# A change to a kernel

A Trainium2 kernel in Tile for eight cores. Each change is traced through the code before it is run; then its result is given, and at the end why.

## The inputs

From the reference program:

~~~python
kernel_name = 'mk_xattn_ffn_d1_seqx_r4_360664'
~~~

The reference program's inputs, by name, type and shape, before any split over the cores:

~~~text
x: bfloat16 [4, 512, 512]
ctx_1024: bfloat16 [4, 512, 256]
L0_xattn_Wq: bfloat16 [512, 512]
L0_xattn_bq: bfloat16 [512]
L0_xattn_Wk: bfloat16 [256, 512]
L0_xattn_bk: bfloat16 [512]
L0_xattn_Wv: bfloat16 [256, 512]
L0_xattn_bv: bfloat16 [512]
L0_xattn_Wkv_dca: bfloat16 [256, 1024]
L0_xattn_bkv_dca: bfloat16 [1024]
L0_xattn_qn_w: bfloat16 [32]
L0_xattn_qn_b: bfloat16 [32]
L0_xattn_kn_w: bfloat16 [32]
L0_xattn_kn_b: bfloat16 [32]
L0_xattn_kn_dca_w: bfloat16 [32]
L0_xattn_kn_dca_b: bfloat16 [32]
L0_xattn_Wo: bfloat16 [512, 512]
L0_xattn_bo: bfloat16 [512]
L0_ffn_Wr: bfloat16 [512, 7]
L0_ffn_br: bfloat16 [7]
L0_ffn_gate_bias: bfloat16 [7]
L0_ffn_Wup: bfloat16 [7, 512, 512]
L0_ffn_bup: bfloat16 [7, 512]
L0_ffn_Wgate: bfloat16 [7, 512, 512]
L0_ffn_bgate: bfloat16 [7, 512]
L0_ffn_Wdown: bfloat16 [7, 512, 512]
L0_ffn_bdown: bfloat16 [7, 512]
L0_ffn_Wsu: bfloat16 [512, 512]
L0_ffn_bsu: bfloat16 [512]
L0_ffn_Wsg: bfloat16 [512, 512]
L0_ffn_bsg: bfloat16 [512]
L0_ffn_Wsd: bfloat16 [512, 512]
L0_ffn_bsd: bfloat16 [512]
~~~

## The kernel

This version passes the check below.

~~~python
import contextlib
import numpy as np
import ml_dtypes
import concourse.bass as bass
from concourse.libnrt import PhysicalAddress, TRN2_NUM_CORES_PER_NODE, get_dma_mask_from_physical, logical_to_physical_core_id
import concourse.tile as tile
from concourse import mybir
BF = mybir.dt.bfloat16
F32 = mybir.dt.float32
AF = mybir.ActivationFunctionType
OP = mybir.AluOpType
AX = mybir.AxisListType
C_ID, C_CEN, C_B, C_EARLY, C_MASK, C_TRI, C_ONE, C_IOTA, C_END = 0, 128, 256, 260, 260, 262, 390, 518, 646
def input_shard_spec():
    return {
        "x": (("core_a", "core_b"), "hbm", None),
        "ctx_1024": (("core_a", "core_b"), None, None),
    }
def _consts():
    p = np.arange(128)
    t = np.zeros((128, C_END), np.float32)
    t[:, C_ID:C_ID + 128] = np.eye(128)
    same = (p[:, None] // 32) == (p[None, :] // 32)
    t[:, C_CEN:C_CEN + 128] = np.eye(128) - same / 32.0
    t[:, C_TRI:C_TRI + 128] = p[:, None] <= p[None, :]
    t[:, C_ONE:C_ONE + 128] = 1.0
    t[:, C_IOTA:C_IOTA + 128] = p[None, :] + 1
    for h in range(4):
        t[:, C_B + h] = (p // 32 == h) / 32.0
    t[:, C_MASK] = p < 112
    t[:, C_MASK + 1] = p >= 112
    return t.astype(ml_dtypes.bfloat16)
def kernel(tc, ins, outs):
    nc = tc.nc
    out = outs[0]
    cst_d = nc.inline_tensor(_consts(), name="cst_tab")
    W = {k: _ap(ins["L0_xattn_" + k]) for k in ("Wq", "bq", "Wk", "bk", "Wv", "bv", "Wkv_dca", "bkv_dca",
                                          "qn_w", "qn_b", "kn_w", "kn_dca_w", "Wo", "bo")}
    F = {k: _ap(ins["L0_ffn_" + k]) for k in ("Wr", "br", "gate_bias", "Wup", "bup", "Wgate", "bgate", "Wdown",
                                         "bdown", "Wsu", "bsu", "Wsg", "bsg", "Wsd", "bsd")}
    with (
        tc.sbuf_pool(name="wts", bufs=1) as wp,
        tc.sbuf_pool(name="acts", bufs=1) as ap,
        tc.sbuf_pool(name="work", bufs=3) as kp,
        tc.psum_pool(name="ps", bufs=1) as pp,
    ):
        pre = tc.sbuf_pool(name="pre", bufs=1)
        pq = pre.__enter__()
        def big(dt=F32):
            return pp.tile([128, 2, 512], dt, name="big", tag="big", bufs=2)
        def one(shape=(128, 512), dt=F32, tag="one"):
            return pp.tile(list(shape), dt, name="one", tag=tag, bufs=4 if tag == "one" else 2)
        ubuf = [ap.tile([128, 4, 128], BF, name=f"ub{i}") for i in range(2)]
        sbuf = [ap.tile([128, 4, 128], BF, name=f"sb{i}") for i in range(2)]
        wz = ap.tile([128, 512], BF, name="wz")
        nc.vector.memset(wz[:], 0.0)
        wps = one()
        for _ in range(10):
            nc.tensor.matmul(wps[:], wz[:, 0:128], wz[:], start=True, stop=True)
        x_sb = ap.tile([128, 2, 512], BF, name="x_sb")
        y_sb = pq.tile([128, 4, 256], BF, name="y_sb")
        cst = wp.tile([128, C_EARLY], BF, name="cst")
        cst2 = wp.tile([128, C_END - C_EARLY], BF, name="cst2")
        wkv = wp.tile([128, 2, 1024], BF, name="wkv")
        wd = wp.tile([128, 2, 1024], BF, name="wd")
        wq = wp.tile([128, 4, 512], BF, name="wq")
        wo = wp.tile([128, 4, 512], BF, name="wo")
        rows = wp.tile([12, 128], BF, name="rows")
        rows2 = wp.tile([12, 128], BF, name="rows2")
        frows = wp.tile([64, 128], BF, name="frows")
        bd = wp.tile([8, 512], BF, name="bd")
        bo_row = wp.tile([1, 512], BF, name="bo_row")
        wr = wp.tile([128, 4, 16], BF, name="wr")
        rbr = wp.tile([2, 16], BF, name="rbr")
        kt = lambda a: a.rearrange("(k p) d -> p k d", p=128)
        bk_v = W["bk"].rearrange("(g hh two d) -> two g hh d", g=2, hh=4, two=2)
        bv_v = W["bv"].rearrange("(g hh two d) -> two g hh d", g=2, hh=4, two=2)
        nc.vector.memset(wr[:], 0.0)
        nc.vector.memset(rbr[:], 0.0)
        nc.vector.memset(rbr[0:1, 15:16], -3.0e38)
        big_loads = []
        def load(eng, out_ap, in_ap, behind=3):
            d = eng.dma_start(out=out_ap, in_=in_ap)
            if len(big_loads) >= behind:
                dep(tc, d, big_loads[-behind], True)
            big_loads.append(d)
        load(nc.sync, x_sb[:], x_rows(ins["x"]), 9)
        load(nc.scalar, cst[:], cst_d[:, 0:C_EARLY], 9)
        load(nc.sync, y_sb[:], kt(ins["ctx_1024"][0]), 9)
        for i in range(2):
            nc.gpsimd.dma_start(out=rows[4 + 2 * i:6 + 2 * i, :].rearrange("g (hh d) -> g hh d", hh=4),
                                in_=(bk_v, bv_v)[i][0])
        nc.gpsimd.dma_start(out=rows[8:12, :], in_=W["bkv_dca"][0:512].rearrange("(g p) -> g p", p=128))
        nc.gpsimd.dma_start(out=rows[0:4, :], in_=W["bq"].rearrange("(g p) -> g p", p=128))
        load(nc.scalar, wkv[:, :, 0:512], kt(W["Wk"]), 9)
        load(nc.sync, wq[:, :, 0:256], kt(W["Wq"][:, 0:256]), 9)
        load(nc.scalar, wd[:, :, 0:512], kt(W["Wkv_dca"][:, 0:512]), 9)
        nc.scalar.preload_act_table_set("natural_log_exp_and_others")
        for i, b in ((8, "qn_b"), (9, "kn_w"), (10, "kn_dca_w"), (11, "qn_w")):
            nc.gpsimd.dma_start(out=rows2[i:i + 1, :].rearrange("a (r d) -> a r d", r=4),
                                in_=W[b].unsqueeze(0).unsqueeze(0).to_broadcast([1, 4, 32]))
        load(nc.sync, wkv[:, :, 512:1024], kt(W["Wv"]), 9)
        load(nc.sync, wd[:, :, 512:1024], kt(W["Wkv_dca"][:, 512:1024]), 5)
        load(nc.sync, wq[:, :, 256:512], kt(W["Wq"][:, 256:512]), 4)
        load(nc.sync, cst2[:], cst_d[:, C_EARLY:C_END], 4)
        load(nc.sync, wo[:], kt(W["Wo"]), 4)
        small = []
        def later(out_ap, in_ap):
            small.append((out_ap, in_ap))
        for i, v in enumerate((bk_v, bv_v)):
            later(rows2[2 * i:2 * i + 2, :].rearrange("g (hh d) -> g hh d", hh=4), v[1])
        later(rows2[4:8, :], W["bkv_dca"][512:1024].rearrange("(g p) -> g p", p=128))
        later(bo_row[:], W["bo"].unsqueeze(0))
        later(wr[:, :, 0:7], F["Wr"].rearrange("(k p) e -> p k e", p=128))
        for o, b in ((0, "br"), (8, "br")):
            later(rbr[0:1, o:o + 7], F[b].unsqueeze(0))
        later(rbr[1:2, 8:15], F["gate_bias"].unsqueeze(0))
        later(frows[0:28, :], F["bup"].rearrange("e (g p) -> (e g) p", p=128))
        later(frows[28:32, :], F["bsu"].rearrange("(g p) -> g p", p=128))
        later(frows[32:60, :], F["bgate"].rearrange("e (g p) -> (e g) p", p=128))
        later(frows[60:64, :], F["bsg"].rearrange("(g p) -> g p", p=128))
        later(bd[0:7, :], F["bdown"][:, :])
        later(bd[7:8, :], F["bsd"].unsqueeze(0))
        def smalls(n):
            for _ in range(n):
                if small:
                    o, i = small.pop(0)
                    nc.gpsimd.dma_start(out=o, in_=i)
        smalls(3)
        wall = [wp.tile([128, 8, 4, 512], BF, name=f"wall{j}") for j in range(3)]
        wu, wg, wdn = [[w[:, (e + 7) % 8] for e in range(8)] for w in wall]
        names = [("Wsu", "Wsg", "Wsd", 7)] + [("Wup", "Wgate", "Wdown", e) for e in range(7)]
        for cols in ((0, 1), (2,)):
            for nms in names:
                e = nms[3]
                for j in cols:
                    load(nc.sync, wall[j][:, e], kt(F[nms[j]] if e == 7 else F[nms[j]][e]))
                    smalls(2)
        ident = cst[:, C_ID:C_ID + 128]
        cen = cst[:, C_CEN:C_CEN + 128]
        tri = cst2[:, C_TRI - C_EARLY:C_TRI - C_EARLY + 128]
        ones = cst2[:, C_ONE - C_EARLY:C_ONE - C_EARLY + 128]
        iota = cst2[:, C_IOTA - C_EARLY:C_IOTA - C_EARLY + 128]
        cmask = cst2[:, C_MASK - C_EARLY:C_MASK - C_EARLY + 2]
        eps = wp.tile([128, 3], F32, name="eps")
        nc.vector.memset(eps[:, 0:1], 1e-5)
        nc.vector.memset(eps[:, 1:2], 1e-6)
        nc.vector.memset(eps[:, 2:3], -1.0)
        prob = ap.tile([128, 2, 8], F32, name="prob")
        pb = ap.tile([128, 2, 8], BF, name="pb")
        nc.vector.memset(prob[:], 1.0)
        nc.vector.memset(pb[:], 1.0)
        v012 = ap.tile([128, 3, 16, 33], BF, name="v012")
        v3 = ap.tile([128, 16, 2, 33], BF, name="v3")
        nc.vector.memset(v012[:, :, :, 32:33], 1.0)
        def ln_stats(src, eps_ap, out2):
            st = kp.tile([128, 6], F32, name="st")
            nc.vector.bn_stats(out=st[:], in_=src)
            nc.vector.bn_aggr(out=out2[:, 0:2], in_=st[:])
            nc.scalar.activation(out=out2[:, 2:3], in_=out2[:, 1:2], func=AF.Ln, bias=eps_ap)
            return nc.scalar.activation(out=out2[:, 3:4], in_=out2[:, 2:3], func=AF.Exp, scale=-0.5)
        yt = pq.tile([128, 2, 512], BF, name="yt")
        xnt = pq.tile([128, 4, 256], BF, name="xnt")
        s4s = []
        for t in range(2):
            s4 = kp.tile([128, 4], F32, name="s4")
            ln_done = ln_stats(x_sb[:, t, :], eps[:, 0:1], s4)
            s4s.append(s4)
        for k in range(2):
            ps = one((128, 512), BF)
            for t in range(4):
                nc.tensor.transpose(ps[:, t * 128:(t + 1) * 128], y_sb[:, t, k * 128:(k + 1) * 128], ident)
            (nc.vector.tensor_copy if k else nc.scalar.copy)(out=yt[:, k, :], in_=ps[:])
        for t in range(2):
            s4 = s4s[t]
            xn = kp.tile([128, 512], BF, name="xn")
            ap_ins = nc.vector.tensor_scalar(out=xn[:], in0=x_sb[:, t, :], scalar1=s4[:, 0:1], scalar2=s4[:, 3:4],
                                             op0=OP.subtract, op1=OP.mult)
            ps = one((128, 4, 128), BF)
            for k in range(4):
                nc.tensor.transpose(ps[:, k, :], xn[:, k * 128:(k + 1) * 128], ident)
            (nc.scalar.copy if t else nc.vector.tensor_copy)(out=xnt[:, :, t * 128:(t + 1) * 128], in_=ps[:])
        rt = wp.tile([128, 12], F32, name="rt")
        ps = one((128, 12), BF)
        nc.tensor.transpose(ps[:], rows[:], ident[0:12, 0:12])
        nc.vector.tensor_copy(out=rt[:], in_=ps[:])
        bk_m = [rt[:, 4 + g:5 + g] for g in range(4)]
        wkv_h = wkv[:].rearrange("p k (h two d) -> p k h two d", two=2, d=32)
        wk = pq.tile([128, 2, 512], BF, name="wk")
        with tc.issue_after(ln_done.ins):
            for half in range(2):
                (nc.vector.tensor_copy if half else nc.scalar.copy)(
                    out=wk[:, :, half * 256:(half + 1) * 256].rearrange("p k (h d) -> p k h d", d=32),
                    in_=wkv_h[:, :, half * 8:(half + 1) * 8, 0, :])
        raw = pq.tile([128, 4, 768], BF, name="raw")
        ckq = pq.tile([128, 4, 768], BF, name="ckq")
        sq = pq.tile([128, 4, 768], BF, name="sq")
        kT = ap.tile([128, 4, 512], BF, name="kT")
        qT = ap.tile([128, 4, 256], BF, name="qT")
        psr = {}
        def raw_k(g):
            psr["k", g] = ps = one()
            for k in range(2):
                nc.tensor.matmul(ps[:, 0:496], wk[:, k, g * 128:(g + 1) * 128], yt[:, k, 0:496], start=(k == 0),
                                 stop=(k == 1))
        def raw_k_out(g):
            nc.scalar.activation(out=raw[:, g, 0:496], in_=psr["k", g][:, 0:496], func=AF.Identity, bias=bk_m[g])
        def raw_q(g):
            psr["q", g] = ps = one((128, 256))
            for k in range(4):
                nc.tensor.matmul(ps[:], wq[:, k, g * 128:(g + 1) * 128], xnt[:, k, :], start=(k == 0), stop=(k == 3))
        def raw_q_out(g):
            nc.vector.tensor_scalar(out=raw[:, g, 512:768], in0=psr["q", g][:], scalar1=rt[:, g:g + 1], scalar2=None,
                                    op0=OP.add)
        def raw_dca():
            ps = one((128, 4, 16))
            for g in range(4):
                for k in range(2):
                    nc.tensor.matmul(ps[:, g, :], wd[:, k, g * 128:(g + 1) * 128], yt[:, k, 496:512],
                                     start=(k == 0), stop=(k == 1))
            nc.vector.tensor_tensor(out=raw[:, :, 496:512], in0=ps[:],
                                    in1=rt[:, 8:12].unsqueeze(2).to_broadcast([128, 4, 16]), op=OP.add)
        def two_parts(early):
            if early:
                b = big()
                return b, b[:, 0, :], b[:, 1, 0:256]
            return None, one()[:], one((128, 256))[:]
        def fill(dst, n):
            for _ in range(n):
                nc.tensor.matmul(dst, wz[:, 0:128], wz[:, 0:512], start=True, stop=True)
        def fill_on(dst, n):
            for _ in range(n):
                nc.tensor.matmul(dst, wz[:, 0:128], wz[:, 0:512], start=False, stop=False, skip_group_check=True)
        def center(g, early, n=0):
            psr["c", g] = b, pk, pv = two_parts(early)
            fill(pk, n)
            nc.tensor.matmul(pk, cen, raw[:, g, 0:512], start=True, stop=True)
            nc.tensor.matmul(pv, cen, raw[:, g, 512:768], start=True, stop=True)
        def center_out(g, eng):
            b, pk, pv = psr["c", g]
            copy = nc.scalar.copy if eng == "act" else nc.vector.tensor_copy
            if b is not None:
                copy(out=ckq[:, g, :], in_=b[:].rearrange("p a n -> p (a n)")[:, 0:768])
            else:
                copy(out=ckq[:, g, 0:512], in_=pk)
                copy(out=ckq[:, g, 512:768], in_=pv)
        def square(g, eng):
            eng.tensor_mul(out=sq[:, g, :], in0=ckq[:, g, :], in1=ckq[:, g, :])
        rstd = [pq.tile([128, 6, 128], BF, name=f"rstd{g}") for g in range(4)]
        last_spread = [None]
        def inv_std(g, early):
            st = one((128, 6, 4))
            for i in range(6):
                nc.tensor.matmul(st[:, i, :], sq[:, g, i * 128:(i + 1) * 128], cst[:, C_B:C_B + 4], start=True,
                                 stop=True)
            lnv = kp.tile([128, 6, 4], F32, name="lnv")
            nc.scalar.activation(out=lnv[:], in_=st[:], func=AF.Ln, bias=eps[:, 1:2])
            dst = rstd[g][:].rearrange("p i (h d) -> p (i h) d", h=4)
            if early:
                nc.scalar.activation(out=dst, in_=lnv[:].rearrange("p i h -> p (i h)").unsqueeze(2).to_broadcast(
                    [128, 24, 32]), func=AF.Exp, scale=-0.5)
                return
            r = kp.tile([128, 6, 4], BF, name="r")
            nc.scalar.activation(out=r[:], in_=lnv[:], func=AF.Exp, scale=-0.5)
            last_spread[0] = nc.gpsimd.tensor_copy(
                out=dst, in_=r[:].rearrange("p i h -> p (i h)").unsqueeze(2).to_broadcast([128, 24, 32]))
        rt2 = wp.tile([128, 12], F32, name="rt2")
        bvt = wp.tile([128, 4], F32, name="bvt")
        cmf = wp.tile([128, 2], F32, name="cmf")
        def vectors2():
            ps = one((128, 12), BF)
            nc.tensor.transpose(ps[:], rows2[:], ident[0:12, 0:12])
            nc.vector.tensor_copy(out=rt2[:], in_=ps[:])
            nc.gpsimd.tensor_add(out=bvt[:], in0=rt2[:, 0:4], in1=rt2[:, 4:8])
            nc.gpsimd.tensor_copy(out=wr[:, :, 8:15], in_=wr[:, :, 0:7])
            nc.gpsimd.tensor_copy(out=cmf[:], in_=cmask)
            nc.gpsimd.tensor_copy(out=v3[:, :, :, 32], in_=cmask.unsqueeze(1).to_broadcast([128, 16, 2]))
        def expand(g, early, n=0):
            psr["e", g] = _, pk, pv = two_parts(early)
            fill(pk, n)
            for i in (4, 5, 0, 1, 2, 3):
                dst = pk[:, i * 128:(i + 1) * 128] if i < 4 else pv[:, (i - 4) * 128:(i - 3) * 128]
                nc.tensor.matmul(dst, rstd[g][:, i, :], ident, start=True, stop=True)
        def normed(g):
            _, pk, pv = psr["e", g]
            nc.vector.scalar_tensor_tensor(out=qT[:, g, :], in0=pv, scalar=rt2[:, 11:12], in1=ckq[:, g, 512:768],
                                           op0=OP.mult, op1=OP.mult)
            nc.vector.tensor_scalar(out=qT[:, g, :], in0=qT[:, g, :], scalar1=rt2[:, 8:9], scalar2=None, op0=OP.add)
            for lo, hi, w in ((0, 496, 9), (496, 512, 10)):
                nc.vector.scalar_tensor_tensor(out=kT[:, g, lo:hi], in0=pk[:, lo:hi], scalar=rt2[:, w:w + 1],
                                               in1=ckq[:, g, lo:hi], op0=OP.mult, op1=OP.mult)
        def value(t, half, act):
            ps = one((128, 8, 32))
            hs = slice(8 * half, 8 * half + 8)
            for k in range(2):
                rhs = wkv_h[:, k, hs, 1, :] if t < 4 else wd[:, k, 512 + 256 * half:768 + 256 * half]
                nc.tensor.matmul(ps[:], yt[:, k, min(t, 3) * 128:min(t, 3) * 128 + 128], rhs, start=(k == 0),
                                 stop=(k == 1))
            if t < 3:
                (nc.scalar.copy if act else nc.vector.tensor_copy)(out=v012[:, t, hs, 0:32], in_=ps[:])
            elif act:
                nc.scalar.mul(out=v3[:, hs, t - 3, 0:32], in_=ps[:], mul=cmf[:, t - 3:t - 2])
            else:
                nc.vector.tensor_scalar(out=v3[:, hs, t - 3, 0:32], in0=ps[:], scalar1=cmf[:, t - 3:t - 2],
                                        scalar2=None, op0=OP.mult)
        x1 = ap.tile([128, 2, 512], F32, name="x1")
        xn2 = ap.tile([128, 2, 512], BF, name="xn2")
        xt2 = ap.tile([128, 4, 256], BF, name="xt2")
        mask = ap.tile([128, 2, 8], BF, name="mask")
        probT = ap.tile([8, 256], BF, name="probT")
        posm = ap.tile([128, 2, 8], F32, name="posm")
        cnt = ap.tile([128, 8], mybir.dt.int32, name="cnt")
        lall = ap.tile([128, 2, 4, 8], F32, name="lall")
        ctxt = ap.tile([128, 2, 4, 128], BF, name="ctxt")
        pos, tms, pas = {}, {}, {}
        def scores(t, g, pr):
            s = big()
            pt = kp.tile([128, 2, 512], BF, name="pt")
            for kt in range(4):
                for j in range(2):
                    b = 32 * (2 * pr + j)
                    nc.tensor.matmul(s[:, j, kt * 128:(kt + 1) * 128], kT[b:b + 32, g, kt * 128:(kt + 1) * 128],
                                     qT[b:b + 32, g, t * 128:(t + 1) * 128], start=True, stop=True)
            nc.scalar.activation(out=pt[:], in_=s[:], func=AF.Exp, scale=float(32 ** -0.5))
            return pt
        def weigh(t, g, pr, pt):
            if pr == 0:
                pos[t, g] = one()
            po = pos[t, g]
            for j in range(2):
                hh = 2 * pr + j
                h = 4 * g + hh
                nc.tensor.matmul(po[:, 66 * hh:66 * hh + 66], pt[:, j, 384:512], v3[:, h].rearrange("p m d -> p (m d)"), start=True, stop=False)
                for kt in range(3):
                    nc.tensor.matmul(po[:, 66 * hh:66 * hh + 33], pt[:, j, kt * 128:(kt + 1) * 128],
                                     v012[:, kt, h, :], start=False, stop=(kt == 2))
            if pr == 0:
                return
            pov = po[:, 0:264].rearrange("p (h m d) -> p h m d", h=4, m=2)
            rl = kp.tile([128, 4, 2], F32, name="rl")
            nc.vector.reciprocal(out=rl[:].unsqueeze(3), in_=pov[:, :, :, 32:33])
            tm = kp.tile([128, 2, 4, 32], BF, name="tm")
            nc.vector.tensor_tensor(out=tm[:].rearrange("p m h d -> p h m d"), in0=pov[:, :, :, 0:32],
                                    in1=rl[:].unsqueeze(3).to_broadcast([128, 4, 2, 32]), op=OP.mult)
            nc.vector.tensor_copy(out=lall[:, t, g, :].rearrange("p (h m) -> p h m", m=2).unsqueeze(3),
                                  in_=pov[:, :, :, 32:33])
            tms[t, g] = tm
        def residual(t):
            pas[t] = one()
            nc.tensor.matmul(pas[t][:], ident, x_sb[:, t, :], start=True, stop=False)
            nc.tensor.matmul(pas[t][:], ones[0:1, :], bo_row[:], start=False, stop=False)
        def context(t, g):
            po = pos[t, g]
            for m in range(2):
                nc.tensor.matmul(po[:, 264:392], tms[t, g][:, m].rearrange("p h d -> p (h d)"), ident,
                                 start=(m == 0), stop=(m == 1))
            nc.vector.tensor_scalar(out=ctxt[:, t, g, :], in0=po[:, 264:392], scalar1=bvt[:, g:g + 1], scalar2=None,
                                    op0=OP.add)
        def project(t, g):
            nc.tensor.matmul(pas[t][:], ctxt[:, t, g, :], wo[:, g, :], start=False, stop=(g == 3))
        s4n = {}
        def norm2_stats(t):
            s4n[t] = s4 = kp.tile([128, 5], F32, name="s5")
            ln_stats(pas[t][:], eps[:, 0:1], s4)
        def norm2_out(t, both):
            pa, s4 = pas[t], s4n[t]
            for half in range(1 if both else 2):
                hs = slice(half * 256, (half + 1) * 256)
                nc.vector.tensor_scalar(out=xn2[:, t, hs], in0=pa[:, hs], scalar1=s4[:, 0:1],
                                        scalar2=s4[:, 3:4], op0=OP.subtract, op1=OP.mult)
            if both:
                nm = kp.tile([128, 2], F32, name="nm")
                nc.vector.tensor_scalar(out=nm[:, 0:1], in0=s4[:, 0:1], scalar1=-1.0, scalar2=None, op0=OP.mult)
                nc.scalar.mul(out=nm[:, 1:2], in_=nm[:, 0:1], mul=s4[:, 3:4])
                nc.scalar.activation(out=xn2[:, t, 256:512], in_=pa[:, 256:512], func=AF.Identity, bias=nm[:, 1:2],
                                     scale=s4[:, 3:4])
        def norm2(t):
            norm2_stats(t)
            norm2_out(t, t == 1)
        def keep(t):
            (nc.scalar.copy if t else nc.vector.tensor_copy)(out=x1[:, t, :], in_=pas[t][:])
        def norm2_t(t, tag="one"):
            ps = one((128, 4, 128), BF, tag)
            for k in range(4):
                nc.tensor.transpose(ps[:, k, :], xn2[:, t, k * 128:(k + 1) * 128], ident)
            nc.vector.tensor_copy(out=xt2[:, :, t * 128:(t + 1) * 128], in_=ps[:])
        lok = ap.tile([128, 1], BF, name="lok")
        def in_range():
            for b in ubuf + sbuf:
                with tc.issue_after(last_spread[0].ins):
                    nc.gpsimd.memset(b[:], 0.0)
            lr = lall[:].rearrange("p t g h -> p (t g h)")
            ge = kp.tile([128, 64], F32, name="ge")
            le = kp.tile([128, 64], F32, name="le")
            nc.gpsimd.tensor_scalar(out=ge[:], in0=lr, scalar1=1e-15, scalar2=None, op0=OP.is_ge)
            nc.gpsimd.tensor_scalar(out=le[:], in0=lr, scalar1=1e15, scalar2=None, op0=OP.is_le)
            nc.gpsimd.tensor_mul(out=ge[:], in0=ge[:], in1=le[:])
            nc.vector.tensor_reduce(out=lok[:], in_=ge[:], axis=AX.X, op=OP.min)
        rt_ps, rt_gt = {}, {}
        def logits(t, tag="one"):
            pgc = one((128, 40), F32, tag)
            pg = pgc[:, 0:16]
            rt_ps[t] = pgc[:, 16:40].rearrange("p (a e) -> p a e", a=3)
            nc.tensor.matmul(pg, ones[0:2, :], rbr[:], start=True, stop=False)
            for k in range(4):
                nc.tensor.matmul(pg, xt2[:, k, t * 128:(t + 1) * 128], wr[:, k, :], start=False, stop=(k == 3))
            gt = kp.tile([128, 16], F32, name="gt")
            m8 = kp.tile([128, 8], F32, name="m8")
            nc.vector.tensor_copy(out=gt[:], in_=pg)
            nc.vector.max(out=m8[:], in_=gt[:, 8:16])
            nc.vector.tensor_scalar(out=mask[:, t, :], in0=gt[:, 8:16], scalar1=m8[:, 1:2], scalar2=None, op0=OP.is_ge)
            rt_gt[t] = gt, m8
        def selected(t):
            gt, m8 = rt_gt[t]
            mk = kp.tile([128, 8], F32, name="mk")
            zz = kp.tile([128, 8], F32, name="zz")
            sm = kp.tile([128, 3], F32, name="sm")
            nc.vector.tensor_scalar(out=mk[:], in0=gt[:, 8:16], scalar1=m8[:, 1:2], scalar2=1.0, op0=OP.is_ge,
                                    op1=OP.subtract)
            nc.vector.scalar_tensor_tensor(out=zz[:], in0=mk[:], scalar=1e30, in1=gt[:, 0:8], op0=OP.mult, op1=OP.add)
            nc.vector.reduce_max(out=sm[:, 2:3], in_=zz[:], axis=AX.X, negate=True)
            ex = nc.scalar.activation(out=zz[:], in_=zz[:], func=AF.Exp, bias=sm[:, 2:3], accum_out=sm[:, 0:1])
            rt_gt[t] = zz, sm
            return ex
        def shares(t):
            zz, sm = rt_gt[t]
            nc.gpsimd.tensor_tensor(out=sm[:, 1:2], in0=sm[:, 0:1], in1=eps[:, 2:3], op=OP.pow)
            nc.gpsimd.tensor_scalar(out=prob[:, t, 0:7], in0=zz[:, 0:7], scalar1=sm[:, 1:2], scalar2=None, op0=OP.mult)
            nc.gpsimd.tensor_copy(out=pb[:, t, 0:7], in_=prob[:, t, 0:7])
        def counts(t):
            pcs = rt_ps[t]
            if t == 0:
                nc.tensor.matmul(pcs[:, 0, :], tri, mask[:, 0, :], start=True, stop=True)
            else:
                nc.tensor.matmul(pcs[:, 2, 7:8], ones, lok[:], start=True, stop=True)
                nc.tensor.matmul(pcs[:, 2, 0:7], ones, mask[:, 0, 0:7], start=True, stop=False)
                nc.tensor.matmul(pcs[:, 2, 0:7], ones, mask[:, 1, 0:7], start=False, stop=True)
                nc.tensor.matmul(pcs[:, 1, :], ones, mask[:, 0, :], start=True, stop=False)
                nc.tensor.matmul(pcs[:, 1, :], tri, mask[:, 1, :], start=False, stop=True)
                nc.vector.tensor_scalar(out=cnt[:, 0:7], in0=pcs[:, 2, 0:7], scalar1=1.0, scalar2=128.0, op0=OP.max,
                                        op1=OP.min)
                okc = kp.tile([128, 1], F32, name="okc")
                nc.vector.reduce_max(out=okc[:], in_=pcs[:, 2, 0:7], axis=AX.X)
                last_cnt[0] = nc.vector.scalar_tensor_tensor(out=cnt[:, 7:8], in0=okc[:], scalar=128.0,
                                                             in1=pcs[:, 2, 7:8], op0=OP.is_le, op1=OP.mult)
            nc.vector.tensor_tensor(out=posm[:, t, :], in0=pcs[:, t, :], in1=mask[:, t, :], op=OP.mult)
        def router(t):
            logits(t)
            counts(t)
            ex = selected(t)
            shares(t)
            return ex
        def router_t(t):
            ps = one((8, 128), BF)
            nc.tensor.transpose(ps[:], pb[:, t, :], ident)
            nc.vector.tensor_copy(out=probT[:, t * 128:(t + 1) * 128], in_=ps[:])
        us = ap.tile([128, 2, 4, 128], BF, name="us")
        gs = ap.tile([128, 4, 256], BF, name="gs")
        last_cnt = [None]
        pus = {}
        def up0(t, lo=0, hi=4):
            if lo == 0:
                pus[t] = one((128, 4, 128))
            for i in range(lo, hi):
                for k in range(4):
                    nc.tensor.matmul(pus[t][:, i, :], wu[0][:, k, i * 128:(i + 1) * 128],
                                     xt2[:, k, t * 128:(t + 1) * 128], start=(k == 0), stop=(k == 3))
        def up0_out(t, lo=0, hi=4):
            for i in range(lo, hi):
                nc.scalar.activation(out=us[:, t, i, :], in_=pus[t][:, i, :], func=AF.Identity,
                                     bias=frt[:, 28 + i:29 + i])
        phs = {}
        def gate0(t):
            phs[t] = one((128, 4, 128))
            for i in range(4):
                for k in range(4):
                    nc.tensor.matmul(phs[t][:, i, :], wg[0][:, k, i * 128:(i + 1) * 128], us[:, t, k, :],
                                     start=(k == 0), stop=(k == 3))
        def gate0_out(t):
            sl = kp.tile([128, 4, 128], BF, name="sl0")
            for i in range(4):
                nc.scalar.activation(out=sl[:, i, :], in_=phs[t][:, i, :], func=AF.Silu, bias=frt[:, 60 + i:61 + i])
            return nc.gpsimd.tensor_mul(out=gs[:, :, t * 128:(t + 1) * 128], in0=sl[:], in1=us[:, t])
        frt = wp.tile([128, 64], F32, name="frt")
        def biases():
            ps = one((128, 64), BF)
            nc.tensor.transpose(ps[:], frows[:], ident[0:64, 0:64])
            nc.vector.tensor_copy(out=frt[:], in_=ps[:])
        groups = [(0, 0), (1, 0), (0, 1), (0, 2), (0, 3), (1, 1), (1, 2), (1, 3)]
        chunks = [(t, g, pr) for t, g in groups for pr in range(2)]
        todo = {i: [] for i in range(16)}
        pts = {}
        def at(i, f, *a):
            todo[i].append(lambda: f(*a))
        at(0, expand, 2, False, 3)
        at(0, normed, 2)
        at(0, inv_std, 3, False)
        at(1, value, 0, 1, False)
        at(1, value, 1, 1, False)
        at(2, expand, 3, False, 1)
        at(2, normed, 3)
        at(2, value, 2, 1, False)
        at(3, value, 3, 1, False)
        at(3, value, 4, 1, False)
        at(6, biases)
        for m, (t, g) in enumerate(groups[:-1]):
            at(2 * m + 2, context, t, g)
        at(8, residual, 0)
        for g in range(3):
            at(9, project, 0, g)
        at(10, project, 0, 3)
        at(11, norm2_stats, 0)
        at(12, norm2_out, 0, False)
        at(12, residual, 1)
        at(12, project, 1, 0)
        at(13, project, 1, 1)
        at(13, keep, 0)
        at(14, norm2_t, 0, "big")
        at(15, project, 1, 2)
        at(15, logits, 0, "big")
        with tc.manual_schedule(engines={mybir.EngineType.PE, mybir.EngineType.Activation, mybir.EngineType.DVE}):
            raw_k(0)
            raw_k_out(0)
            raw_q(0)
            raw_q_out(0)
            raw_dca()
            raw_k(1)
            raw_k_out(1)
            raw_q(1)
            raw_q_out(1)
            value(0, 0, True)
            center(0, True)
            center_out(0, "act")
            center(1, True)
            square(0, nc.vector)
            center_out(1, "act")
            value(1, 0, True)
            raw_k(2)
            raw_q(2)
            inv_std(0, True)
            square(1, nc.vector)
            vectors2()
            raw_q_out(2)
            raw_k_out(2)
            value(2, 0, True)
            expand(0, True, 2)
            inv_std(1, True)
            normed(0)
            center(2, False)
            center_out(2, "act")
            expand(1, False, 3)
            pts[0] = scores(*chunks[0])
            normed(1)
            raw_k(3)
            raw_q(3)
            pts[1] = scores(*chunks[1])
            raw_k_out(3)
            raw_q_out(3)
            square(2, nc.vector)
            value(3, 0, True)
            value(4, 0, True)
            inv_std(2, False)
            center(3, False, 3)
            center_out(3, "act")
            square(3, nc.vector)
            for i, p in enumerate(chunks):
                if i + 2 < 16:
                    pts[i + 2] = scores(*chunks[i + 2])
                weigh(*p, pts.pop(i))
                for f in todo[i]:
                    f()
            fill_on(pas[1][:], 1)
            context(1, 3)
            fill_on(pas[1][:], 1)
            project(1, 3)
            norm2(1)
            up0(0)
            up0_out(0)
            selected(0)
            counts(0)
            shares(0)
            fill(one()[:], 8)
            norm2_t(1)
            fill(one()[:], 2)
            keep(1)
            in_range()
            logits(1)
            up0(1, 0, 3)
            up0_out(1, 0, 2)
            last_exp = selected(1)
            counts(1)
            up0(1, 3, 4)
            up0_out(1, 2, 4)
            shares(1)
            gate0(0)
            router_t(0)
        _, ns = nc.values_load_multi_w_load_instructions(
            cnt[0:1, 0:8], [mybir.EngineType.PE, mybir.EngineType.Activation, mybir.EngineType.DVE,
                            mybir.EngineType.Pool, mybir.EngineType.SP], min_val=0,
            max_val=128, skip_runtime_bounds_check_because="clamped to 1..128, or to 0..128, when it is written")
        *ns, fast = ns
        regs_of = {}
        for eng, name in ((nc.tensor, "pe"), (nc.vector, "dve"), (nc.scalar, "act")):
            regs = [eng.shape_register(i) for i in range(7)]
            shapes = [[(1, n)] for n in ns]
            if name == "act":
                regs += [eng.shape_register(7 + i) for i in range(7)]
                shapes += [[(1, n), (128, 4)] for n in ns]
            for i in range(0, len(regs), 4):
                eng.move_shape(regs[i:i + 4], shapes[i:i + 4])
            regs_of[name] = regs
        def sized(name, e, f, aps, kw):
            r = regs_of[name][e - 1]
            return f(**{k: a.shape_from_register(r) for k, a in aps.items()}, **kw)
        def exact_attention(xp):
            parts = ((0, 496), (496, 512))
            tm = xp.tile([128, 2, 512], BF, name="xtm")
            with tc.For_i(0, 32) as i:
                t, h = i // 16, i % 16
                g, hh = h // 4, h % 4
                vh = [v012[:, kt, bass.ds(h, 1), 0:32] for kt in range(3)]
                vh += [v3[:, bass.ds(h, 1), m, 0:32] for m in range(2)]
                qm = xp.tile([128, 128], BF, name="xqm")
                nc.vector.tensor_tensor(
                    out=qm[:].unsqueeze(1), in0=qT[:, bass.ds(g, 1), bass.ds(t * 128, 128)],
                    in1=cst[:, bass.ds(hh + C_B, 1)].unsqueeze(2).to_broadcast([128, 1, 128]), op=OP.mult)
                s = one()
                nc.tensor.matmul(s[:], qm[:], kT[:, bass.ds(g, 1), :], start=True, stop=True)
                mx = xp.tile([128, 2], F32, name="xmx")
                nl = xp.tile([128, 2], F32, name="xnl")
                p = xp.tile([128, 512], BF, name="xp")
                sc = 32 * float(32 ** -0.5)
                for j, (lo, hi) in enumerate(parts):
                    nc.vector.reduce_max(out=mx[:, j:j + 1], in_=s[:, lo:hi], axis=AX.X)
                nc.vector.tensor_scalar(out=mx[:], in0=mx[:], scalar1=-sc, scalar2=None, op0=OP.mult)
                for j, (lo, hi) in enumerate(parts):
                    nc.scalar.activation(out=p[:, lo:hi], in_=s[:, lo:hi], func=AF.Exp, scale=sc,
                                         bias=mx[:, j:j + 1], accum_out=nl[:, j:j + 1])
                nc.vector.reciprocal(out=nl[:], in_=nl[:])
                for j, (lo, hi) in enumerate(parts):
                    nc.vector.tensor_scalar(out=p[:, lo:hi], in0=p[:, lo:hi], scalar1=nl[:, j:j + 1], scalar2=None,
                                            op0=OP.mult)
                ps = one((128, 4, 128), BF)
                for kt in range(4):
                    nc.tensor.transpose(ps[:, kt, :], p[:, kt * 128:(kt + 1) * 128], ident)
                pT = xp.tile([128, 4, 128], BF, name="xpT")
                nc.vector.tensor_copy(out=pT[:], in_=ps[:])
                po = one((128, 32))
                for j, v in enumerate(vh):
                    nc.tensor.matmul(po[:], pT[:, min(j, 3), :], v, start=(j == 0), stop=(j == 4))
                nc.vector.tensor_copy(out=tm[:].rearrange("p t d -> p (t d)")[:, bass.ds(i * 32, 32)], in_=po[:])
            for t in range(2):
                pc = one((128, 4, 128))
                for g in range(4):
                    nc.tensor.matmul(pc[:, g, :], tm[:, t, g * 128:(g + 1) * 128], ident, start=True, stop=True)
                nc.vector.tensor_tensor(out=ctxt[:, t], in0=pc[:],
                                        in1=bvt[:].unsqueeze(2).to_broadcast([128, 4, 128]), op=OP.add)
                residual(t)
                for g in range(4):
                    project(t, g)
        def exact_ffn(xp):
            for t in range(2):
                acc = one()
                nc.tensor.matmul(acc[:], probT[:, t * 128:(t + 1) * 128], bd[:], start=True, stop=True)
                nc.vector.tensor_tensor(out=x1[:, t, :], in0=acc[:], in1=x1[:, t, :], op=OP.add)
            with tc.For_i(0, 8) as e:
                u = xp.tile([128, 4, 256], BF, name="xu")
                h = xp.tile([128, 4, 256], F32, name="xh")
                s = xp.tile([128, 4, 256], BF, name="xs")
                for w, src, dst, col in ((wall[0], xt2, u, 0), (wall[1], u, h, 32)):
                    ph = big()
                    pv = ph[:].rearrange("p a (b n) -> p (a b) n", b=2)
                    for i in range(4):
                        for k in range(4):
                            nc.tensor.matmul(pv[:, i, :], w[:, bass.ds(e, 1), k, i * 128:(i + 1) * 128], src[:, k, :],
                                             start=(k == 0), stop=(k == 3))
                    nc.vector.tensor_tensor(out=dst[:], in0=pv, in1=frt[:, bass.ds(col + 4 * e, 4)].unsqueeze(
                        2).to_broadcast([128, 4, 256]), op=OP.add)
                nc.scalar.activation(out=s[:], in_=h[:], func=AF.Silu)
                nc.vector.tensor_mul(out=s[:], in0=s[:], in1=u[:])
                for t in range(2):
                    acc = one()
                    for k in range(4):
                        nc.tensor.matmul(acc[:], s[:, k, t * 128:(t + 1) * 128], wall[2][:, bass.ds(e, 1), k, :],
                                         start=(k == 0), stop=(k == 3))
                    nc.vector.scalar_tensor_tensor(out=x1[:, t, :], in0=acc[:], scalar=prob[:, t, bass.ds(e, 1)],
                                                   in1=x1[:, t, :], op0=OP.mult, op1=OP.add)
            for a in (posm, prob, pb, probT, us, gs):
                nc.vector.memset(a[:], 0.0)
        pre.__exit__(None, None, None)
        with tc.If(fast < 128, name="exact"):
            with tc.sbuf_pool(name="exact", bufs=1) as xp:
                exact_attention(xp)
                for t in range(2):
                    norm2(t)
                    keep(t)
                    norm2_t(t)
                for t in range(2):
                    last_exp = router(t)
                    router_t(t)
                exact_ffn(xp)
        junk = wp.tile([1, 1], F32, name="junk")
        to_silu = nc.scalar.activation(out=junk[:], in_=posm[0:1, 0, 0:1], func=AF.Silu)
        ffn = tc.sbuf_pool(name="ffn", bufs=2, reuse_waits="tile")
        fp = ffn.__enter__()
        selTs, gTs, sels = {}, {}, {}
        xbuf = [fp.tile([128, 4, 128], BF, name=f"xb{i}", bufs=1) for i in range(2)]
        pss = fp.tile([128, 8], F32, name="pss", bufs=1)
        def gather(e):
            sel = fp.tile([128, 2, 128], BF, name=f"sel{e}", bufs=1)
            for t in range(2):
                nc.vector.tensor_scalar(out=sel[:, t, :], in0=iota, scalar1=posm[:, t, e - 1:e], scalar2=None,
                                        op0=OP.is_equal)
            px = one((128, 4, 128))
            for k in range(4):
                for t in range(2):
                    sized("pe", e, nc.tensor.matmul, dict(out=px[:, k, :], rhs=sel[:, t, :]),
                          dict(lhsT=xn2[:, t, k * 128:(k + 1) * 128], start=(t == 0), stop=(t == 1)))
            r = regs_of["act"][6 + e]
            with tc.issue_after(to_silu.ins):
                nc.scalar.activation(out=xbuf[e % 2][:].shape_from_register(r), in_=px[:].shape_from_register(r),
                                     func=AF.Copy)
            sels[e] = sel
        def back(e):
            sel = sels[e]
            px = big()
            for t in range(2):
                nc.tensor.matmul(px[:, 0, t * 128:(t + 1) * 128], sel[:, t, :], ident, start=True, stop=True)
            for t in range(2):
                nc.tensor.matmul(px[:, 0, 256:257], sel[:, t, :], pb[:, t, e - 1:e], start=(t == 0), stop=(t == 1))
            selT = fp.tile([128, 2, 128], BF, name=f"selT{e}", bufs=1)
            nc.scalar.copy(out=selT[:].rearrange("p t n -> p (t n)"), in_=px[:, 0, 0:256])
            nc.vector.tensor_copy(out=pss[:, e:e + 1], in_=px[:, 0, 256:257])
            selTs[e] = selT
        def up(e):
            col = 4 * (e - 1)
            pu = one((128, 4, 128))
            for i in range(4):
                for k in range(4):
                    sized("pe", e, nc.tensor.matmul, dict(out=pu[:, i, :], rhs=xbuf[e % 2][:, k, :]),
                          dict(lhsT=wu[e][:, k, i * 128:(i + 1) * 128], start=(k == 0), stop=(k == 3)))
            for i in range(4):
                sized("dve", e, nc.vector.tensor_scalar, dict(out=ubuf[e % 2][:, i, :], in0=pu[:, i, :]),
                      dict(scalar1=frt[:, col + i:col + i + 1], scalar2=None, op0=OP.add))
        def gate(e):
            col = 32 + 4 * (e - 1)
            ph = one((128, 4, 128))
            for i in range(4):
                for k in range(4):
                    sized("pe", e, nc.tensor.matmul, dict(out=ph[:, i, :], rhs=ubuf[e % 2][:, k, :]),
                          dict(lhsT=wg[e][:, k, i * 128:(i + 1) * 128], start=(k == 0), stop=(k == 3)))
            if True:
                for i in range(4):
                    sized("act", e, nc.scalar.activation, dict(out=sbuf[e % 2][:, i, :], in_=ph[:, i, :]),
                          dict(func=AF.Silu, bias=frt[:, col + i:col + i + 1]))
            gT = fp.tile([128, 4, 128], BF, name=f"gT{e}", bufs=1)
            nc.vector.tensor_mul(out=gT[:], in0=sbuf[e % 2][:], in1=ubuf[e % 2][:])
            gTs[e] = gT
        gate0(1)
        gather(1)
        gate0_out(0)
        gather(2)
        up(1)
        last_gs = gate0_out(1)
        router_t(1)
        for e in range(1, 8):
            if e + 2 < 8:
                gather(e + 2)
            if e + 1 < 8:
                up(e + 1)
            gate(e)
            back(e)
        shapes = [[128, 2, 256], [128, 1, 256], [128, 1, 256]]
        mine = [ap.tile(s, BF, name=f"mine{i}") for i, s in enumerate(shapes)]
        every = [fp.tile([128, 7, s[1] * 256], BF, name=f"every{i}", bufs=1) for i, s in enumerate(shapes)]
        for ev in every:
            with tc.issue_after(last_gs.ins):
                nc.gpsimd.memset(ev[:], 0.0)
        def base(acc, t, c, first):
            cs = slice(c * 256, (c + 1) * 256)
            ts = slice(t * 128, (t + 1) * 128)
            nc.tensor.matmul(acc, probT[:, ts], bd[:, cs], start=first, stop=False, skip_group_check=True)
            for k in range(4):
                nc.tensor.matmul(acc, gs[:, k, ts], wdn[0][:, k, cs], start=False, stop=False, skip_group_check=True)
        def down(e0, c):
            es = [e for e in (e0, e0 + 1) if e < 8]
            pe = big()
            for i, e in enumerate(es):
                for k in range(4):
                    nc.tensor.matmul(pe[:, 0, i * 256:(i + 1) * 256], gTs[e][:, k, :],
                                     wdn[e][:, k, c * 256:(c + 1) * 256], start=(k == 0), stop=(k == 3))
            eo = fp.tile([128, 512], BF, name="eo", bufs=4)
            for i, e in enumerate(es):
                dst, src = eo[:, i * 256:(i + 1) * 256], pe[:, 0, i * 256:(i + 1) * 256]
                if i == 0:
                    nc.scalar.mul(out=dst, in_=src, mul=pss[:, e:e + 1])
                else:
                    nc.vector.tensor_scalar(out=dst, in0=src, scalar1=pss[:, e:e + 1], scalar2=None, op0=OP.mult)
            return [(e, eo[:, i * 256:(i + 1) * 256]) for i, e in enumerate(es)]
        def scatter(acc, t, eos):
            for e, eo in eos:
                nc.tensor.matmul(acc, selTs[e][:, t, :], eo, start=False, stop=(e == 7), skip_group_check=True)
        acc = one((128, 2, 256))
        for t in range(2):
            base(acc[:, t, :], t, 0, t == 0)
        prev = None
        for e0 in (1, 3, 5, 7):
            cur = down(e0, 0)
            if prev:
                for t in range(2):
                    scatter(acc[:, t, :], t, prev)
            prev = cur
        accs = [one((128, 256)) for _ in range(2)]
        base(accs[0][:], 0, 1, True)
        for t in range(2):
            scatter(acc[:, t, :], t, prev)
        nc.vector.tensor_tensor(out=mine[0][:], in0=acc[:], in1=x1[:, :, 0:256], op=OP.add)
        base(accs[1][:], 1, 1, True)
        eos = []
        for e0 in (1, 3, 5, 7):
            eos += down(e0, 1)
        for t in range(2):
            scatter(accs[t][:], t, eos)
            nc.vector.tensor_tensor(out=mine[1 + t][:, 0, :], in0=accs[t][:], in1=x1[:, t, 256:512], op=OP.add)
        with tc.collective(replica_groups=[list(range(8))], shared_outs=[e[:] for e in every], sems=3) as cc:
            for arm in tc.SwitchCoreId([mybir.EngineType.Pool]):
                rank, root, masks = routes(arm)
                if not rank:
                    cc.wait_entry_barrier(synchronizes=[])
                for i in range(3):
                    if rank:
                        cc.remote_dma(every[i][:, rank - 1, :], mine[i][:].rearrange("p t d -> p (t d)"),
                                      remote_sem=cc.sems[i], pid=root, routing_id=arm.pa.rid,
                                      dma_engine_mask=masks[rank])
                    else:
                        cc.wait_inc(cc.sems[i], sum(bin(m).count("1") for m in masks[1:]), acquire=[every[i][:]])
        orow = out.rearrange("b (hb t p) d -> p (b hb) t d", hb=2, t=2)
        for i, (ts, cs) in enumerate(((slice(0, 2), slice(0, 256)), (slice(0, 1), slice(256, 512)),
                                      (slice(1, 2), slice(256, 512)))):
            nc.scalar.dma_start(out=orow[:, 0, ts, cs], in_=mine[i][:])
            nc.sync.dma_start(out=orow[:, 1:8, ts, cs], in_=every[i][:].rearrange("p r (t d) -> p r t d", d=256))
        ffn.__exit__(None, None, None)
def routes(arm):
    phys = [logical_to_physical_core_id(lg, arm.node_id_4, trn_type="TRN2") for lg in range(TRN2_NUM_CORES_PER_NODE)]
    first = arm.logical - arm.logical % 8
    masks = [get_dma_mask_from_physical(phys[first + r], phys[first]) for r in range(8)]
    return arm.logical % 8, PhysicalAddress.from_phys(phys[first]).pnc, masks
def dep(tc, later, earlier, sync):
    tc.add_manual_dep(later.ins, earlier.ins.name,
                      mybir.DependencyInfo(mybir.DependencyClass.Sync if sync else mybir.DependencyClass.NoSync,
                                           mybir.DependencyReason.DATA), reason="order")
def x_rows(x):
    return x[0].rearrange("(t p) d -> p t d", p=128)
def _ap(h):
    return h[tuple(slice(None) for _ in h.shape)]
~~~

## The check

Each version is built for the chip and then run in the instruction-level simulator with its race detector on. The run must end, and the outputs must be finite and agree with the reference within bounds. A version can fail by a data race, a semaphore race, a deadlock, NaN or inf, wrong values, a read of memory that it has not written, or a refusal by the build. The simulator fills memory that was never written with NaN and refuses most reads of bytes that still belong to an earlier tile. Tile gives a tile its slot at its first write; tiles of one tag take their slots in the order in which the code first writes them, while other ready work may be reordered; a deadlock over slots is found when the kernel is built.

## Change 1, to the kernel above

~~~diff
--- before.py
+++ after.py
@@ -364,13 +364,14 @@
             ln_stats(pas[t][:], eps[:, 0:1], s4)
         def norm2_out(t, both):
             pa, s4 = pas[t], s4n[t]
+            if both:
+                nm = kp.tile([128, 2], F32, name="nm")
+                nc.vector.tensor_scalar(out=nm[:, 0:1], in0=s4[:, 0:1], scalar1=-1.0, scalar2=None, op0=OP.mult)
             for half in range(1 if both else 2):
                 hs = slice(half * 256, (half + 1) * 256)
                 nc.vector.tensor_scalar(out=xn2[:, t, hs], in0=pa[:, hs], scalar1=s4[:, 0:1],
                                         scalar2=s4[:, 3:4], op0=OP.subtract, op1=OP.mult)
             if both:
-                nm = kp.tile([128, 2], F32, name="nm")
-                nc.vector.tensor_scalar(out=nm[:, 0:1], in0=s4[:, 0:1], scalar1=-1.0, scalar2=None, op0=OP.mult)
                 nc.scalar.mul(out=nm[:, 1:2], in_=nm[:, 0:1], mul=s4[:, 3:4])
                 nc.scalar.activation(out=xn2[:, t, 256:512], in_=pa[:, 256:512], func=AF.Identity, bias=nm[:, 1:2],
                                      scale=s4[:, 3:4])
@@ -479,6 +480,7 @@
         def gate0_out(t):
             sl = kp.tile([128, 4, 128], BF, name="sl0")
             for i in range(4):
+              with tc.issue_after(to_silu.ins):
                 nc.scalar.activation(out=sl[:, i, :], in_=phs[t][:, i, :], func=AF.Silu, bias=frt[:, 60 + i:61 + i])
             return nc.gpsimd.tensor_mul(out=gs[:, :, t * 128:(t + 1) * 128], in0=sl[:], in1=us[:, t])
         frt = wp.tile([128, 64], F32, name="frt")
@@ -593,7 +595,6 @@
             up0_out(1, 2, 4)
             shares(1)
             gate0(0)
-            router_t(0)
         _, ns = nc.values_load_multi_w_load_instructions(
             cnt[0:1, 0:8], [mybir.EngineType.PE, mybir.EngineType.Activation, mybir.EngineType.DVE,
                             mybir.EngineType.Pool, mybir.EngineType.SP], min_val=0,
@@ -762,6 +763,7 @@
         gather(2)
         up(1)
         last_gs = gate0_out(1)
+        router_t(0)
         router_t(1)
         for e in range(1, 8):
             if e + 2 < 8:
~~~

### Trace

1. The hunks, in order.
 - `norm2_out`: allocation of `nm` (kp, [128,2] F32, bufs=3) and the DVE write of `nm[:, 0:1]` move ahead of the DVE write of `xn2[:, t, 0:256]`; only for `both`.
 - `gate0_out`: each of the four ACT Silu instructions is wrapped in `tc.issue_after(to_silu.ins)`; touches `phs[t]`, `sl0`, `frt`.
 - `router_t(0)` leaves the end of the manual block; it uses a PSUM "one" tile (8,128) BF, `pb[:, 0, :]`, `probT[:, 0:128]`.
 - `router_t(0)` reappears after `last_gs = gate0_out(1)`, before `router_t(1)`.

2. `nm`: who writes its inputs? `nc.vector.bn_aggr(out=out2[:, 0:2], ...)` writes `s4[:, 0:1]`, and `ln_stats` precedes `norm2_out` in `norm2`. The moved instruction reads only that column, so it no longer sits behind the ACT result `s4[:, 3:4]`. Bn_aggr and the moved op are neighbours on DVE, a read after write that the Trainium skill (VectorE: DVE Perf Modes) says the drain does not protect. Tile derives that dependence from the tile accesses and emits the semaphore. Closed.

3. Does the move expose a PSUM collision? Earlier, ACT's `nc.scalar.mul` waited for `nm[:, 0:1]`, which DVE issued after its read of `pa[:, 0:256]`. That incidental order is gone: `nm` may be ready while DVE still reads `pa`, and ACT then reads `pa[:, 256:512]` of the same 2 KiB bank. The Trainium skill (PSUM — Partial Sum Buffer) counts read against read in one bank and quadrant as a collision. However, both are accesses of one tile, `pas[1]`, and Tile serializes any same-bank pair of two engines within a tensor. The DVE read is still traced first, so the ACT activation waits on it directly. No cycle: the DVE op needs only `s4`. In the exact branch `norm2(t)` makes the same pair, and t=0 takes the two-half loop with no `nm`. Closed by the bank tracking.

4. Is `to_silu` bound when `gate0_out` runs? Both calls, `gate0_out(0)` and `gate0_out(1)`, stand after `to_silu = nc.scalar.activation(out=junk[:], ...)`; it is a variable of `kernel`, reached by closure. The 14/16-space indentation is valid Python.

5. Can the edge make a cycle? `to_silu` is on ACT and reads `posm[0:1, 0, 0:1]`, written by `counts` and perhaps zeroed in the If. It does not read `phs` or anything after it. All four Silus are later on ACT; the edge runs forward. `gather` uses the same anchor in `with tc.issue_after(to_silu.ins)`, so its ACT copies sit behind it too. Pool's multiply is outside the block. Closed.

6. `router_t(0)` across the If: are the values right? Fast path: `shares(0)` writes `pb[:, 0, 0:7]`, and column 7 stays 1.0 from the memset; nothing alters pb[:,0] until the transpose. Exact path: the branch itself calls `router(t)` and `router_t(t)` for t=0,1, so `exact_ffn`'s read of `probT` is preceded by writes of both halves. Its closing loop zeroes `posm, prob, pb, probT, us, gs`. The late transpose then reads `pb` = 0 and writes 0 to `probT[:, 0:128]`, as `router_t(1)` does for 128:256. So `bd` is not added twice. Closed.

7. First read of `probT` outside the branch: `base(acc[:, t, :], t, 0, t == 0)`, after the e loop, reading columns 0:128 for t=0. `router_t(0)` is earlier in the code, so the write is tracked before it. Nothing between reads `probT`: `back` reads `pb`, not `probT`. The branch's memset covers any unwritten bytes. Closed.

8. Slots of "one" (4). `phs[0]` is held across the If in both versions; in exact_attention the peak is `phs[0]`, `pas[0]`, a `pc`, `pas[1]` = 4, with `pc` releasable; removing the router tile only relieves this. After the If the first writes go `phs[1]`, px1, px2 (four with `phs[0]`), pu1, router 0, router 1. pu1 takes the slot of `phs[0]` or px1, both with earlier ACT readers. Router 0 takes another freed by `gather` copies or `gate0_out(1)`. None of those readers needs `probT`; later trips alternate px, pu, ph with readers likewise traced first. No slot cycle follows.

9. Transpose legality: BF in, BF PSUM out, 128 columns unit step, even run; DVE evacuates to SBUF. The operands are unchanged by the move.

10. The riskiest new access is ACT's read of `pas[1]` freed from the wait behind DVE's read, closed by same-bank serialization within the tile. The moved transpose after the zeroing is closed by `pb` being among the zeroed tiles. The forecast is a pass, with slot ordering as the residual risk.

Verdict before the run: it passes the check (chance of passing: 90 in 100).

### Result

The version deadlocked.

~~~text
concourse.bass_interp.DeadlockException: Deadlock detected!
Tile one_1157 (needed by I-1138, BassTileConditionalBlock from kernel.py::692) is waiting for a slot of tag 'one' (without tag= or offset=, a tile's tag is its name) of pool 'ps' (bufs=4); only 1 of that tag's slots is held (by one_1062), but this control-flow block can't start until as many are free as its body uses.
If the tiles on a line above must be live at the same time, raise bufs= for their tag or give some of them another tag.
Core 0, ins I-1382, InstActivation from kernel.py::704 deadlocked waiting for instruction I-1255, InstTensorTensor from kernel.py::447 to complete in instruction I-1382
Core 0, ins I-1382, InstActivation from kernel.py::704 deadlocked waiting for instruction I-1374, InstMemset from kernel.py::690 to complete in instruction I-1382
Core 0, ins I-1383, BassTilePoolBoundary (alloc boundary of pool ffn) from kernel.py::706 deadlocked waiting for instruction I-1380, BassTilePoolBoundary (release boundary of pool exact) from kernel.py::693 to start in instruction I-1383
Core 0, ins I-1390, InstMatmult from kernel.py::478 deadlocked waiting for instruction I-1378, InstMemset from kernel.py::690 to complete in instruction I-1390
Core 0, ins I-1390, InstMatmult from kernel.py::478 deadlocked waiting for instruction I-1307, InstMatmult from kernel.py::665 to start in instruction I-1390
Core 0, ins I-1390, InstMatmult from kernel.py::478 deadlocked waiting for instruction I-1369, InstMatmult from kernel.py::685 to start in instruction I-1390
Core 0, ins I-1391, InstMatmult from kernel.py::478 deadlocked waiting for instruction I-1378, InstMemset from kernel.py::690 to complete in instruction I-1391
Core 0, ins I-1391, InstMatmult from kernel.py::478 deadlocked waiting for instruction I-1369, InstMatmult from kernel.py::685 to start in instruction I-1391
[cut]
~~~

## Trying a fix

The message says that the `tc.If` block (692) waits for free slots of tag `one`; only `one_1062` is held. Recounted, this must be `phs[0]`: `gate0(0)` writes it before the If, and `gate0_out(0)` is its only reader. Those Silus need just `phs[0]` and `frt`, so before the change they could be scheduled ahead of the block. Change 1 puts them behind `to_silu` (704), which reads `posm` and so waits for I-1374, the closing memset (690) inside the block. Thus block, slot, Silu, `to_silu` and block form a circle. Lines 706 and 478 wait behind it; the message is cut. One repair is to let `phs[0]` be read before the If. Only t=0 needs that: `phs[1]` is first written after the block, because `gate0(1)` reads the `us` zeroed there. The copies in `gather` read tiles written after it too.

~~~diff
--- before.py
+++ after.py
@@ -481,5 +481,5 @@
             sl = kp.tile([128, 4, 128], BF, name="sl0")
             for i in range(4):
-              with tc.issue_after(to_silu.ins):
+              with (tc.issue_after(to_silu.ins) if t else contextlib.nullcontext()):
                 nc.scalar.activation(out=sl[:, i, :], in_=phs[t][:, i, :], func=AF.Silu, bias=frt[:, 60 + i:61 + i])
             return nc.gpsimd.tensor_mul(out=gs[:, :, t * 128:(t + 1) * 128], in0=sl[:], in1=us[:, t])
~~~

Without the edge at t=0 the four Silus can precede the block and free `phs[0]`, leaving all four `one` slots for its body, as in the passing kernel. For t=1 the edge stays and runs forward. The remaining risk is the moved `router_t(0)`: it adds one `one` tile after the If, behind `phs[1]`, two `px` and `pu`, whose readers are all traced earlier. No further circle shows, so a pass is expected. Chance of passing: 91 in 100.

The patched version passed the check.

The pass confirms that the t=0 edge closed the circle and that the edge can stay for t=1. The patch cures the fault and gives up part of the change: the four Silus of `gate0_out(0)` are no longer tied behind `to_silu`. The moved `router_t(0)` passed along with it. How the Silus were ordered against the block was not printed, and the patched version was not run on a chip.

## Why change 1 failed

The rule comes from the message: this control-flow block cannot start until as many slots of tag `one` are free as its body uses. The body of `tc.If(fast < 128, name="exact")` allocates many tiles of tag "one" (`s`, `ps`, `po`, `pc`, `pas[t]` and others) from four slots, and three free ones were refused. Before the change the early Silus were protected by standing outside `tc.manual_schedule` and touching no tensor that the block writes.

On a chip. The build stops while the instructions are being ordered, so no program exists and nothing reaches a chip.

The trace in hindsight. Steps 5 and 8 went wrong. Step 5 asked "Can the edge make a cycle?" and tested only data reads and the order in the code. It noted that `posm` is "perhaps zeroed in the If" but did not conclude that `to_silu`, and now the Silus behind it, must follow the whole block. Step 6 even listed the zeroing loop.

Step 8 said "`phs[0]` is held across the If in both versions", taking the position in the code for the order of issue. It also counted a live peak of four including `phs[0]`, as if the body could start with three free slots. Its "No slot cycle follows" is therefore false, and step 10 named the wrong access as the riskiest.

Comparing the operands of `nc.scalar.activation(out=sl[:, i, :], in_=phs[t][:, i, :]` with the tensors the block writes would have shown the freedom that the new edge removes.

Step 7 is also wrong that "The branch's memset covers any unwritten bytes": on the fast path that memset does not run, and `probT` is whole only because the two `router_t` calls write all of it. Moving `router_t(0)` does not enter this cycle, and the patched version keeps that move.

To carry over. When an ordering edge is added to an instruction that uses a pooled tile first written before a Tile control-flow block, check whether the edge's anchor must follow that block. If it does, count the tile's slot as held against everything the block's body uses of that tag.
